# A change to a kernel

A Trainium2 kernel in raw Bass. Each change is traced through the code before it is run; then its result is given, and at the end why.

## The inputs

From the reference program:

~~~python
kernel_name = 'mk_xattn_ffn_d2_seqx_r8_b73f66'
~~~

The reference program's inputs, by name, type and shape:

~~~text
x: float32 [4, 512, 128]
ctx_1024: float32 [4, 154, 128]
mask_Bx1x1xS2_ik0: int32 [4, 1, 1, 154]
L0_xattn_ln1_w: float32 [128]
L0_xattn_ln1_b: float32 [128]
L0_xattn_ln2_w: float32 [128]
L0_xattn_ln2_b: float32 [128]
L0_xattn_Wq: float32 [128, 1024]
L0_xattn_Wkv: float32 [128, 2048]
L0_xattn_Wo: float32 [1024, 128]
L0_ffn_Wr: float32 [128, 8]
L0_ffn_br: float32 [8]
L0_ffn_Wd: float32 [8, 128, 16]
L0_ffn_bd: float32 [8, 16]
L0_ffn_Wu: float32 [8, 16, 128]
L0_ffn_bu: float32 [8, 128]
L1_xattn_Wq: float32 [128, 128]
L1_xattn_bq: float32 [128]
L1_xattn_Wk: float32 [128, 128]
L1_xattn_bk: float32 [128]
L1_xattn_Wv: float32 [128, 128]
L1_xattn_bv: float32 [128]
L1_xattn_Wo: float32 [128, 128]
L1_xattn_bo: float32 [128]
L1_ffn_router_w: float32 [128, 8]
L1_ffn_w1: float32 [8, 128, 352]
L1_ffn_v1: float32 [8, 128, 352]
L1_ffn_w2: float32 [8, 352, 128]
L1_ffn_bias: float32 [128]
~~~

## The kernel

This version passes the check below. Parts that the changes do not touch are left out, as marked.

~~~python
from contextlib import ExitStack
import numpy as np
import concourse.bass as bass
from concourse import mybir
F32 = mybir.dt.float32
F32R = mybir.dt.float32r
BF16 = mybir.dt.bfloat16
I32 = mybir.dt.int32
ALU = mybir.AluOpType
ACT = mybir.ActivationFunctionType
AX = mybir.AxisListType
P = 128
B, S, D = 4, 512, 128
C = 154
CT = C - P
TOK = B * S
NT = TOK // P
QT = S // P
H0, DH0 = 16, 64
PAIRS = H0 // 2
KV0 = C + S
NK = -(-KV0 // P)
KT = NK - 1
KTAIL = KV0 - KT * P
TAIL = KT * P
KC, KO, KH = 334, 332, 333
KW = TAIL + 32
KX = TAIL + 64
E = 8
R = 16
F = 352
H1, DH1 = 16, 8
G1 = 4
F_TILES = [(j * P, min(P, F - j * P)) for j in range(-(-F // P))]
NF = len(F_TILES)
EPS = 1e-5
NEG = -1.0e9
UNITS0 = PAIRS * B
STEPS = UNITS0 * QT
UNITS = 2 * B
LN = QT + 2
N_FIRST = 5
N_PARAMS = 12
GH = 4
UNITS1 = B * GH
TAILS = G1 * CT
def constants():
    p = np.arange(P)
    ident = np.eye(P, dtype=np.float32)
# ... lines 50 to 66 left out
C_IDENT, C_DIM, C_EXP, C_SEL, C_GROUP = 0, P, 2 * P, 2 * P + E, 3 * P + E
C_LOW, C_FIXED, C_PLACE = C_GROUP + G1, C_GROUP + G1 + 2, C_GROUP + G1 + 4
C_ALL = C_PLACE + P
def rounds_of(s):
    u, n = divmod(s, QT)
    if u + 1 >= UNITS0:
        return None
    return [("q", u + 1, 0), ("k", u + 1, 0), ("k", u + 1, 1), ("v", u + 1, 0)][n]
def side_of(s):
    u, n = divmod(s, QT)
    b, i = divmod(u, PAIRS)
    if n == QT - 1:
        return ("vt", u + 1, 0) if u + 1 < UNITS0 else None
    if b > 0 and (i, n) in ((1, 1), (1, 2), (2, 0), (2, 1)):
        return "wo", b - 1, ((1, 1), (1, 2), (2, 0), (2, 1)).index((i, n))
    if b + 1 < B and (i, n) == (3, 0):
        return "xt", b + 1, 0
    return None
def build(nc, a, out):
    with ExitStack() as ctx:
        def sb(name, shape, dt=F32):
            return ctx.enter_context(nc.sbuf_tensor(name, shape, dt))
        def sem(name):
            return ctx.enter_context(nc.semaphore(name))
        ps = ctx.enter_context(nc.psum_tensor("ps", [P, 8, 512], F32))
        flat_ps = ps[:].rearrange("p b k -> p (b k)")
        consts = sb("consts", [P, C_ALL])
        ident = consts[:, C_IDENT:C_IDENT + P]
# ... lines 95 to 106 left out
        sd = sb("sd", [P, B * LN])
        rstd = sb("rstd", [P, B * LN])
        ctxT = sb("ctxT", [P, B, C])
        kvc = sb("kvc", [P, B, C])
        cols = sb("cols", [P, 5])
        rows = sb("rows", [P, 2, D])
        wd = sb("wd", [P, E, R])
# ... lines 114 to 119 left out
        wo0 = sb("wo0", [P, PAIRS, D])
        ws = sb("ws", [P, PAIRS, 2, 3, P], F32R)
        kvf = sb("kvf", [P, KX])
        kvh = sb("kvh", [P, 2, KX], F32R)
        kvl = sb("kvl", [P, 2, KX], F32R)
        qk = sb("qk", [P, 2, 2, S + KV0 + 2], F32R)
        qh, ql = qk[:, 0, :, 0:S], qk[:, 1, :, 0:S]
        kh, kl = qk[:, 0, :, S:S + KV0], qk[:, 1, :, S:S + KV0]
        v0 = sb("v0", [P, 3, NK, P])
        v_own = sb("v_own", [DH0, P])
        prob = sb("prob", [P, 3, 2, KV0])
        prob_tail = sb("prob_tail", [P, 3, DH0])
        nmax = sb("nmax", [P, 3, 2])
        den = sb("den", [P, 3, 2])
        rdn = sb("rdn", [P, 3, 2])
        pT = sb("pT", [P, 2, 2 * KT + 2, S])
        inv = sb("inv", [P, 3, P])
        big = sb("big", [P, 2, PAIRS, S])
        lg = sb("lg", [P, NT, E])
        gate = sb("gate", [P, NT, E])
        g2 = sb("g2", [P, NT, E])
        eq = sb("eq", [P, NT, E])
        hot = sb("hot", [P, NT, E])
        wgt = sb("wgt", [P, NT, E])
        red = sb("red", [P, NT])
        wsum = sb("wsum", [P, NT])
        flat_big = pT[:].rearrange("p s k q -> p (s k q)")
        used = {"n": 0}
        def carve(*shape):
            n = int(np.prod(shape))
            v = flat_big[:, used["n"]:used["n"] + n]
            used["n"] += n
            names = "abcd"[:len(shape)]
            if len(shape) == 1:
                return v
            return v.rearrange(f"p ({' '.join(names)}) -> p {' '.join(names)}", **dict(zip(names, shape)))
        used["n"] = (2 * KT + 2) * S
        ctx_in = carve(B, 2, D)
        ctxn = carve(B, 2, D)
        mask_r = carve(B, C).bitcast(I32)
        valid_r = carve(B, C)
        wraw = big[:, 1, :, 0:3 * P].rearrange("p j (k m) -> p j k m", k=3)
        used["n"] = 0
        probm = carve(2, G1, S)
        probt = carve(2, S)
        vm = carve(GH, D)
        vt = carve(GH, D)
# ... lines 167 to 193 left out
        mask_i = sb("mask_i", [P, B], I32)
        mask_t = sb("mask_t", [P, B], I32)
        wT = flat_big[0:E, 0:TOK]
        flat_big0 = big[:, 0, :, :].rearrange("p j q -> p (j q)")
        xnT = flat_big0[:, 0:TOK]
        acc = flat_big0[:, TOK:2 * TOK].rearrange("p (t d) -> p t d", t=NT)
        hidden = flat_big[:, TOK:2 * TOK]
        used["n"] = 0
        gg = carve(NF, S)
# ... lines 203 to 208 left out
        wcol = sb("wcol", [P, 2, NT])
        names = """x_first x_rest ctx_loaded first_params params_loaded mask_loaded w_loaded
            expert_even expert_odd dve_step pool_step var_ready sd_ready lat_ready
            ct_done ct_act ct_dve xt0_done kvf_ready kv_split ws_split
            pr_done side_done wo_added q_lo k_lo hi_done v_act v_dve
            s_done m_done e_done r_done n_done t0_done t1_done t2_done ev0 ev1 ev2 pv_done o_done
            wo_last x1_done ln_ready xt_done xnT_done logits_done logit_ready gate_exp hT_done h_gelu
# ... lines 216 to 223 left out
        from_one = {"act": ["gelu_done"],
                    "dve": ["x3_done", "o1_done", "h_done", "acc_done"]}
        def link(eng, ins):
            dve_n[0] += 1
            ins.then_inc(s["dve_step"], 1)
            eng.wait_ge(s["dve_step"], dve_n[0])
        pr_no = {("q", 0, 0): 0, ("k", 0, 0): 1, ("k", 0, 1): 2, ("v", 0, 0): 3}
        side_no = {("vt", 0, 0): 0}
        for step in range(STEPS):
            if rounds_of(step) is not None:
                pr_no[rounds_of(step)] = len(pr_no)
            if side_of(step) is not None:
                side_no[side_of(step)] = len(side_no)
        pr_order, side_order = list(pr_no), list(side_no)
        def wait_taken(eng, kind, w, c):
            name, n = {"q": ("q_lo", w + 1), "k": ("k_lo", 2 * w + c + 1), "v": ("v_act", w + 1), "vt": ("v_dve", w + 1),
                       "wo": ("wo_added", QT * w + c + 1), "xt": ("kvf_ready", w + 1)}[kind]
            eng.wait_ge(s[name], n)
        def scores_view(h):
            return flat_ps[:, 1024 * h:1024 * h + 1026].rearrange("p (c k) -> p c k", c=2)[:, :, 0:KH]
        T0, T1, PVB, PR = 4, 5, 6, 7
        CN, CI = [T1, 0, 2, T0], [PVB, 1, 3, PVB]
        block = ctx.enter_context(nc.Block())
        @block.sync
        def _(sp):
            m = a["mask_Bx1x1xS2_ik0"].rearrange("b o u c -> (b o u) c")
            xs = a["x"].rearrange("b (t p) d -> p (b t) d", p=P)
            c = a["ctx_1024"]
            sp.dma_start(x[:, 0:QT, :], xs[:, 0:QT, :]).then_inc(s["x_first"], 16)
            sp.dma_start(ctx_in[:, :, 0, :], c[:, 0:P, :].rearrange("b p d -> p b d")).then_inc(s["ctx_loaded"], 16)
            sp.dma_start(ctx_in[0:CT, :, 1, :], c[:, P:C, :].rearrange("b p d -> p b d")).then_inc(s["ctx_loaded"], 16)
            params = [(consts[:], a["shape_consts"])]
            for n, name in enumerate(["L0_xattn_ln1_w", "L0_xattn_ln1_b", "L0_xattn_ln2_w", "L0_xattn_ln2_b",
                                      "L0_ffn_bd"]):
                src = a[name] if len(a[name].shape) == 1 else a[name].rearrange("e r -> (e r)")
                params.append((cols[:, n:n + 1], src.rearrange("(p o) -> p o", o=1)))
            for n, name in enumerate(["L1_xattn_bo", "L1_ffn_bias"]):
                params.append((rows[:, n, :], a[name].partition_broadcast(P)))
            params.append((wd[:], a["L0_ffn_Wd"].rearrange("e d r -> d e r")))
            params.append((wu[:], a["L0_ffn_Wu"].rearrange("e r d -> (e r) d")))
            params.append((wr0[:], a["L0_ffn_Wr"]))
            params.append((wr1[:], a["L1_ffn_router_w"]))
            params.append((br[:], a["L0_ffn_br"].partition_broadcast(P)))
            params.append((bu[:], a["L0_ffn_bu"]))
            params.append((wo1[:], a["L1_xattn_Wo"]))
            params.append((b_slots[:], a["b_slots"]))
            params.append((wo0[:], a["L0_xattn_Wo"].rearrange("(j p) d -> p j d", p=P)))
            for dst, src in params[:N_FIRST]:
                sp.dma_start(dst, src).then_inc(s["first_params"], 16)
            assert len(params) == N_FIRST + N_PARAMS
            sp.dma_start(x[:, QT:NT, :], xs[:, QT:NT, :]).then_inc(s["x_rest"], 16)
            sp.dma_start(mask_r, m.rearrange("b c -> (b c)").partition_broadcast(P)
                         .rearrange("p (b c) -> p b c", b=B)).then_inc(s["mask_loaded"], 16)
            sp.dma_start(mask_i[:], a["mask_by_key"][0:P, :]).then_inc(s["mask_loaded"], 16)
            sp.wait_ge(s["pool_step"], 1)
            for g in range(G1):
                sp.dma_start(mask_t[CT * g:CT * (g + 1), :], a["mask_by_key"][P:C, :]).then_inc(s["mask_loaded"], 16)
            for dst, src in params[N_FIRST:]:
                sp.dma_start(dst, src).then_inc(s["params_loaded"], 16)
            w1, v1, w2 = a["L1_ffn_w1"], a["L1_ffn_v1"], a["L1_ffn_w2"]
            def load_expert(e, par, name):
                sp.dma_start(we1[:, par, 0, :], w1[bass.ds(e, 1), :, :].rearrange("e d f -> d (e f)")).then_inc(s[name], 16)
                sp.dma_start(we1[:, par, 1, :], v1[bass.ds(e, 1), :, :].rearrange("e d f -> d (e f)")).then_inc(s[name], 16)
                for j, (f0, fn) in enumerate(F_TILES):
                    sp.dma_start(we2[0:fn, par, j, :],
                                 w2[bass.ds(e, 1), f0:f0 + fn, :].rearrange("e f d -> f (e d)")).then_inc(s[name], 16)
            sp.wait_ge(s["wo_last"], QT)
            for dst, src in ((wq1, a["Wq_slots"]), (wk1, a["Wk_slots"]), (wv1h, a["Wv_heads"]),
                             (tails, a["tail_consts"].rearrange("p (h m) -> p h m", h=GH + 1)),
                             (bv1, a["bv_heads"].partition_broadcast(P).rearrange("p (h m) -> p h m", h=GH))):
                sp.dma_start(dst, src).then_inc(s["second_loaded"], 16)
            load_expert(0, 0, "expert_even")
            load_expert(1, 1, "expert_odd")
            with sp.Fori(1, E // 2) as it:
                sp.wait_ge(s["down_done"], it * (2 * B) - B)
                load_expert(it * 2, 0, "expert_even")
                sp.wait_ge(s["down_done"], it * (2 * B))
                load_expert(it * 2 + 1, 1, "expert_odd")
            o = out.rearrange("b (t p) d -> p (b t) d", p=P)
            for c in range(B):
                sp.wait_ge(s["acc_done"], 1 + (E - 1) * B + c + 1)
                sp.dma_start(o[:, QT * c:QT * (c + 1), :], acc[:, QT * c:QT * (c + 1), :]).then_inc(s["out_stored"], 16)
            sp.wait_ge(s["out_stored"], 16 * B)
        @block.tensor
        def _(pe):
            mm = nc.tensor.matmul
            tr = nc.tensor.transpose
            def context_transposes(b):
                if b == B - 1:
                    pe.wait_ge(s["kvf_ready"], 1)
                    pe.wait_ge(s["ct_act"], 1)
                for src, bank in ((ctxn, CN[b]), (ctx_in, CI[b])):
                    tr(ps[:, bank, 0:P], src[:, b, 0, :], ident)
                    last = tr(ps[:, bank, P:C], src[0:CT, b, 1, :], ident[0:CT, 0:CT])
                last.then_inc(s["ct_done"], 1)
            def three_pass(o, w_high, w_low, x_high, x_low):
                mm(o, w_high, x_high, start=True, stop=False)
                mm(o, w_high, x_low, start=False, stop=False)
                return mm(o, w_low, x_high, start=False, stop=True)
            def projection(kind, w, c):
                b, pair = divmod(w, PAIRS)
                n = pr_no[kind, w, c]
                if n > 0:
                    wait_taken(pe, *pr_order[n - 1])
                if pair == 0 and kind == "q":
                    pe.wait_ge(s["kv_split"], 2 * b + 2)
                if b == 0 and kind == "q":
                    pe.wait_ge(s["ws_split"], 3 * pair + 3)
                xh, xl = kvh[:, b % 2, :], kvl[:, b % 2, :]
                if kind == "q":
                    last = three_pass(ps[:, PR, :], ws[:, pair, 0, 0, :], ws[:, pair, 1, 0, :], xh[:, C:KV0], xl[:, C:KV0])
                elif kind == "k":
                    k = slice(0, KC) if c == 0 else slice(KC, KV0)
                    last = three_pass(ps[:, PR, 0:k.stop - k.start], ws[:, pair, 0, 1, :], ws[:, pair, 1, 1, :],
                                      xh[:, k], xl[:, k])
                else:
                    for t in range(QT):
                        k = slice(t * P, (t + 1) * P)
                        last = three_pass(ps[:, PR, k], xh[:, k], xl[:, k], ws[:, pair, 0, 2, :], ws[:, pair, 1, 2, :])
                last.then_inc(s["pr_done"], 1)
            def side(kind, w, c):
                n = side_no[kind, w, c]
                if n > 0:
                    wait_taken(pe, *side_order[n - 1])
                if kind == "vt":
                    b, pair = divmod(w, PAIRS)
                    xh, xl = kvh[:, b % 2, :], kvl[:, b % 2, :]
                    k, kx = slice(QT * P, TAIL), slice(TAIL, KX)
                    wh, wl = ws[:, pair, 0, 2, :], ws[:, pair, 1, 2, :]
                    three_pass(ps[:, T1, 0:P], xh[:, k], xl[:, k], wh, wl)
                    last = three_pass(ps[0:DH0, T1, P:2 * P], xh[:, kx], xl[:, kx], wh, wl)
                elif kind == "wo":
                    if c == 0:
                        pe.wait_ge(s["params_loaded"], 16 * N_PARAMS)
                    pe.wait_ge(s["o_done"], PAIRS * (w + 1))
                    for j in range(PAIRS):
                        last = mm(ps[:, T1, 0:P], big[:, w % 2, j, c * P:(c + 1) * P], wo0[:, j, :],
                                  start=(j == 0), stop=(j == PAIRS - 1))
                else:
                    for t in range(QT):
                        last = tr(ps[:, T1, t * P:(t + 1) * P], xn[:, QT * w + t, :], ident)
                last.then_inc(s["side_done"], 1)
            def scores(t):
                u, n = divmod(t, QT)
                if n == 0:
                    pe.wait_ge(s["q_lo"], u + 1)
                    pe.wait_ge(s["k_lo"], 2 * u + 2)
                if t == 0:
                    pe.wait_ge(s["ct_dve"], B)
                    pe.wait_ge(s["ct_act"], B)
                q = slice(n * P, (n + 1) * P)
                for i, (qs, ks) in enumerate(((qh, kh), (ql, kh), (qh, kl))):
                    for c in range(2):
# ... lines 377 to 384 left out
            def turn_four(t, h):
                pe.wait_ge(s["e_done"], 2 * t + h + 1)
                if h == 0 and t > 0:
                    pe.wait_ge(s["ev2"], t)
                if h == 1 and t > 0:
                    pe.wait_ge(s["ev1"], t)
                for k in range(QT):
                    last = tr(ps[:, T0 + h, k * P:(k + 1) * P], prob[:, t % 3, h, k * P:(k + 1) * P], ident)
                last.then_inc(s["t1_done" if h else "t0_done"], 1)
            def turn_rest(t):
# ... lines 395 to 398 left out
                tr(ps[0:DH0, T0, 2 * P:3 * P], prob_tail[:, t % 3, :], ident)
                tr(ps[:, T0, 3 * P:4 * P], inv[:, t % 3, :], ident).then_inc(s["t2_done"], 1)
            def pv(u, part):
                if part == 0:
                    pe.wait_ge(s["ev0"], QT * u + QT)
                    pe.wait_ge(s["ev1"], QT * u + QT)
                    pe.wait_ge(s["v_act"], u + 1)
                    pe.wait_ge(s["v_dve"], u + 1)
                    if u > 0:
                        pe.wait_ge(s["o_done"], u)
                if part == 2:
                    pe.wait_ge(s["ev2"], QT * u + QT)
                for k in ((0, 1), (2,), (3, 4), (5,))[part]:
                    for h in range(2):
                        i = QT * h + k if k < QT else (2 * QT + h if k == QT else 2 * KT)
                        last = mm(ps[DH0 * h:DH0 * h + DH0, PVB, :], v0[:, u % 3, k, DH0 * h:DH0 * h + DH0],
                                  pT[:, u % 2, i, :], start=(k == 0), stop=(k == KT))
                if part == 3:
                    last.then_inc(s["pv_done"], 1)
            pe.wait_ge(s["first_params"], 16 * N_FIRST)
            pe.wait_ge(s["lat_ready"], 1)
            for t in range(QT):
                last = tr(ps[:, T0, t * P:(t + 1) * P], xn[:, t, :], ident)
            last.then_inc(s["xt0_done"], 1)
            context_transposes(0)
            projection("q", 0, 0)
            projection("k", 0, 0)
            projection("k", 0, 1)
            pe.wait_ge(s["lat_ready"], 2)
            for b in range(1, B):
                context_transposes(b)
            projection("v", 0, 0)
            pe.wait_ge(s["ct_dve"], 1)
            pe.wait_ge(s["ct_act"], 1)
            side("vt", 0, 0)
            for t in range(STEPS + QT + 1):
                if t < STEPS:
                    scores(t)
# ... lines 437 to 443 left out
                    pv((t - 1) // QT - 1, (t - 1) % QT)
                if 1 <= t <= STEPS:
                    turn_four(t - 1, 0)
                    if t == 1:
                        wait_taken(pe, "vt", 0, 0)
                    if side_of(t - 1) is not None:
                        wait_taken(pe, *side_of(t - 1))
                    turn_four(t - 1, 1)
                if t < STEPS and rounds_of(t) is not None:
                    projection(*rounds_of(t))
            pe.wait_ge(s["o_done"], UNITS0)
            for t in range(QT):
                for j in range(PAIRS):
                    last = mm(ps[:, t, 0:P], big[:, (B - 1) % 2, j, t * P:(t + 1) * P], wo0[:, j, :],
                              start=(j == 0), stop=(j == PAIRS - 1))
                last.then_inc(s["wo_last"], 1)
            def transpose_xn(stage, c):
                pe.wait_ge(s["ln_ready"], B * stage + c + 1)
                for t in range(QT):
                    last = nc.tensor.transpose(ps[:, 4 + c, t * P:(t + 1) * P], xn[:, QT * c + t, :], ident)
                last.then_inc(s["xt_done"], 1)
# ... lines 465 to 673 left out
        def _(act):
            cp = nc.scalar.copy
            af = nc.scalar.activation
            for n, name in enumerate(["L0_xattn_Wq", "L0_xattn_Wkv", "L0_xattn_Wkv"]):
                src = a[name][:, H0 * DH0 * (n // 2):H0 * DH0 * (n // 2 + 1)].rearrange("d (j m) -> d j m", j=PAIRS)
                act.dma_start(wraw[:, :, n, :], src).then_inc(s["w_loaded"], 16)
            for n in from_one["act"]:
                act.sem_inc(s[n], 1)
            root_n = [0]
            def roots(first=0, past=NT):
                root_n[0] += 1
                act.wait_ge(s["var_ready"], root_n[0])
                af(sd[:, first:past], mv[:, first:past, 1], ACT.Sqrt).then_inc(s["sd_ready"], 1)
            def context(b):
                act.wait_ge(s["ct_done"], b + 1)
                cp(ctxT[:, b, :], ps[:, CI[b], 0:C]).then_inc(s["ct_act"], 1)
            def high(kind, w, c):
                act.wait_ge(s["pr_done"], pr_no[kind, w, c] + 1)
                if kind == "q":
                    cp(qh[:, w % 2, :], ps[:, PR, :]).then_inc(s["hi_done"], 1)
                elif kind == "k":
                    k = slice(0, KC) if c == 0 else slice(KC, KV0)
                    cp(kh[:, w % 2, k], ps[:, PR, 0:k.stop - k.start]).then_inc(s["hi_done"], 1)
                else:
                    cp(v0[:, w % 3, 0:QT, :], ps[:, PR, :].rearrange("p (t m) -> p t m", t=QT)).then_inc(s["v_act"], 1)
            def exps(t, h):
                act.wait_ge(s["m_done"], 2 * t + h + 1)
                if t > 2 and h == 0:
# ... lines 702 to 704 left out
            def keep_four(t):
# ... lines 706 to 709 left out
                cp(pT[:, u % 2, 0:QT, n * P:(n + 1) * P],
                   ps[:, T0, :].rearrange("p (k q) -> p k q", k=QT)).then_inc(s["ev0"], 1)
            def keep_rest(t):
                u, n = divmod(t, QT)
                act.wait_ge(s["t2_done"], t + 1)
                cp(pT[:, u % 2, 2 * QT:2 * KT + 2, n * P:(n + 1) * P],
                   ps[:, T0, :].rearrange("p (k q) -> p k q", k=4)).then_inc(s["ev2"], 1)
            roots(0, LN)
            context(0)
            roots(LN, B * LN)
            high("q", 0, 0)
            high("k", 0, 0)
            high("k", 0, 1)
            for b in range(1, B):
                context(b)
            high("v", 0, 0)
            for t in range(STEPS + 2):
                if t > 1:
                    keep_rest(t - 2)
# ... lines 729 to 858 left out
        def _(dve):
# ... lines 860 to 869 left out
            def inverse(first, past):
                dve.wait_ge(s["sd_ready"], ln_n[0] + 1)
                ln_n[0] += 1
                link(dve, v.reciprocal(rstd[:, first:past], sd[:, first:past]))
            def apply(t, src, dst):
                p = src.shape[0]
                return ts(dst, src, mv[0:p, t, 0:1], rstd[0:p, t:t + 1], ALU.subtract, ALU.mult)
# ... lines 877 to 887 left out
            def sources(b):
                return ([(LN * b + t, x[:, QT * b + t, :], xn[:, QT * b + t, :]) for t in range(QT)]
                        + [(LN * b + QT, ctx_in[:, b, 0, :], ctxn[:, b, 0, :]),
                           (LN * b + QT + 1, ctx_in[0:CT, b, 1, :], ctxn[0:CT, b, 1, :])])
            def first_stats(*batches):
                moments([(i, src) for b in batches for i, src, _ in sources(b)])
                var = mv[:, LN * batches[0]:LN * (batches[-1] + 1), 1].rearrange("p (b t) -> p b t", t=LN)
                ts(var[:, :, 0:QT], var[:, :, 0:QT], 1.0 + EPS, EPS * EPS, ALU.mult, ALU.add)
                ts(var[:, :, QT:LN], var[:, :, QT:LN], EPS, None, ALU.add).then_inc(s["var_ready"], 1)
            def first_apply(*batches):
                inverse(LN * batches[0], LN * (batches[-1] + 1))
                for b in batches:
                    for i, src, dst in sources(b):
                        ins = apply(i, src, dst)
                ins.then_inc(s["lat_ready"], 1)
            for n in from_one["dve"]:
                dve.sem_inc(s[n], 1)
# ... lines 905 to 909 left out
            def masks():
                dve.wait_ge(s["mask_loaded"], 16 * 6)
                tc(valid_m[:, 0, :], mask_i[:])
                tc(valid_m[:, 1, :], mask_t[:])
                link(dve, tc(valid_r, mask_r))
                ts(valid_m[:], valid_m[:], 0.0, None, ALU.not_equal)
                link(dve, ts(valid_r, valid_r, 0.0, None, ALU.not_equal))
                link(dve, rd(any_valid[:], valid_r, AX.X, ALU.max))
                for k in range(2):
                    ts(mcol[:, :, 2 * k], valid_m[:, k, :], 1.0 / DH1 ** 0.5, None, ALU.mult)
                    ts(mcol[:, :, 2 * k + 1], valid_m[:, k, :], -NEG, NEG, ALU.mult, ALU.add)
                link(dve, ts(valid_r[0:1], valid_r[0:1], -NEG, NEG, ALU.mult, ALU.add))
                for k in range(2):
                    tt(mcol[:, :, 2 * k + 1], mcol[:, :, 2 * k + 1], any_valid[:], ALU.mult)
                link(dve, tc(neg_row[:], valid_r[0:1]))
            def latents_out(b, bank):
                if b > 0:
                    dve.wait_ge(s["kv_split"], 2 * b)
                return ts(kvf[:, 0:S], ps[:, bank, :], cols[:, 2:3], cols[:, 3:4], ALU.mult, ALU.add)
            def context_out(b):
                dve.wait_ge(s["ct_done"], b + 1)
                ts(kvc[:, b, :], ps[:, CN[b], 0:C], cols[:, 0:1], cols[:, 1:2],
                   ALU.mult, ALU.add).then_inc(s["ct_dve"], 1)
            def low(kind, w, c):
                if kind == "v":
                    return
                i = 3 * w + {"q": 1, "k": 2 + c}[kind]
                dve.wait_ge(s["hi_done"], i)
                if kind == "q":
                    tt(ql[:, w % 2, :], ps[:, PR, :], qh[:, w % 2, :].bitcast(F32), ALU.subtract).then_inc(s["q_lo"], 1)
                else:
                    k = slice(0, KC) if c == 0 else slice(KC, KV0)
                    tt(kl[:, w % 2, k], ps[:, PR, 0:k.stop - k.start], kh[:, w % 2, k].bitcast(F32),
                       ALU.subtract).then_inc(s["k_lo"], 1)
            def side_out(kind, w, c):
                dve.wait_ge(s["side_done"], side_no[kind, w, c] + 1)
                if kind == "vt":
                    tc(v0[:, w % 3, QT, :], ps[:, T1, 0:P])
                    tt(v0[0:DH0, w % 3, KT, :], ps[0:DH0, T1, P:2 * P], v_own[:], ALU.mult).then_inc(s["v_dve"], 1)
                elif kind == "wo":
                    tt(x[:, QT * w + c, :], x[:, QT * w + c, :], ps[:, T1, 0:P], ALU.add).then_inc(s["wo_added"], 1)
                else:
                    latents_out(w, T1).then_inc(s["kvf_ready"], 1)
            def take_max(t, h):
                dve.wait_ge(s["s_done"], 2 * t + h + 1)
                rd(nmax[:, t % 3, h:h + 1], scores_view(h), AX.XY, ALU.max, negate=True).then_inc(s["m_done"], 1)
            def invert(t):
                dve.wait_ge(s["e_done"], 2 * t + 2)
                v.reciprocal(rdn[:, t % 3, :], den[:, t % 3, :]).then_inc(s["r_done"], 1)
            def keep_other_four(t):
                u, n = divmod(t, QT)
                dve.wait_ge(s["t1_done"], t + 1)
                if n == 0 and u > 1:
                    dve.wait_ge(s["pv_done"], u - 1)
                tc(pT[:, u % 2, QT:2 * QT, n * P:(n + 1) * P],
                   ps[:, T1, :].rearrange("p (k q) -> p k q", k=QT)).then_inc(s["ev1"], 1)
            def head_out(u):
                b, pair = divmod(u, PAIRS)
                dve.wait_ge(s["pv_done"], u + 1)
                tt(big[:, b % 2, pair, :], ps[:, PVB, :], pT[:, u % 2, 2 * KT + 1, :], ALU.mult).then_inc(s["o_done"], 1)
            dve.wait_ge(s["x_first"], 16)
            dve.wait_ge(s["ctx_loaded"], 32)
            first_stats(0)
            first_apply(0)
            dve.wait_ge(s["first_params"], 16 * N_FIRST)
            dve.wait_ge(s["xt0_done"], 1)
            latents_out(0, T0).then_inc(s["kvf_ready"], 1)
            context_out(0)
            dve.wait_ge(s["x_rest"], 16)
            first_stats(1, 2, 3)
            tc(identb[:], ident)
            tc(neg_place[:], consts[0:1, C_PLACE:C_PLACE + P])
            first_apply(1, 2, 3)
            masks()
            low("q", 0, 0)
            low("k", 0, 0)
            low("k", 0, 1)
            for b in range(1, B):
                context_out(b)
            side_out("vt", 0, 0)
            for t in range(STEPS + QT + 1):
                if t < STEPS:
                    take_max(t, 0)
# ... lines 993 to 998 left out
                    keep_other_four(t - 1)
                if t < STEPS:
                    invert(t)
                if t > QT and (t - 1) % QT == QT - 1:
                    head_out((t - 1) // QT - 1)
            dve.wait_ge(s["params_loaded"], 16 * N_PARAMS)
            tt(b_slots[:], b_slots[:], fixed_rows.unsqueeze(2).broadcast_to([P, 2, GH]),
               ALU.add).then_inc(s["b_slots_done"], 1)
            norm_x(0)
            norm_x(1)
# ... lines 1009 to 1184 left out
        def _(pool):
# ... lines 1186 to 1192 left out
            def split_weights(pair):
                raw = wraw[:, pair, :, :]
                g.tensor_scalar(raw[:, 0, :], raw[:, 0, :], 1.0 / DH0 ** 0.5, None, ALU.mult).then_inc(s["ws_split"], 1)
                pool.wait_ge(s["ws_split"], 3 * pair + 1)
                g.tensor_copy(ws[:, pair, 0, :, :], raw).then_inc(s["ws_split"], 1)
                pool.wait_ge(s["ws_split"], 3 * pair + 2)
                g.tensor_tensor(ws[:, pair, 1, :, :], raw, ws[:, pair, 0, :, :].bitcast(F32),
                                ALU.subtract).then_inc(s["ws_split"], 1)
            def split_kv(b):
                pool.wait_ge(s["kvf_ready"], b + 1)
                pool.wait_ge(s["ct_dve"], b + 1)
                parts = ((slice(0, C), kvc[:, b, :]), (slice(C, KV0), kvf[:, 0:S]),
                         (slice(KW, KW + KTAIL), kvf[:, S - KTAIL:S]))
                for cols_of, src in parts:
                    ins = g.tensor_copy(kvh[:, b % 2, cols_of], src)
                ins.then_inc(s["kv_split"], 1)
                pool.wait_ge(s["kv_split"], 2 * b + 1)
                for cols_of, src in parts:
                    ins = g.tensor_tensor(kvl[:, b % 2, cols_of], src, kvh[:, b % 2, cols_of].bitcast(F32), ALU.subtract)
                ins.then_inc(s["kv_split"], 1)
            def tails_and_sums(t):
                if t > 2:
                    pool.wait_ge(s["t2_done"], t - 2)
                for h in range(2):
                    pool.wait_ge(s["e_done"], 2 * t + h + 1)
                    g.tensor_copy(prob_tail[:, t % 3, 32 * h:32 * h + KTAIL],
                                  prob[:, t % 3, h, TAIL:KV0]).then_inc(s["n_done"], 1)
                pool.wait_ge(s["r_done"], t + 1)
                g.tensor_copy(inv[:, t % 3, :].rearrange("p (h d) -> p h d", h=2),
                              rdn[:, t % 3, :].unsqueeze(2).broadcast_to([P, 2, DH0])).then_inc(s["n_done"], 1)
            pool.wait_ge(s["w_loaded"], 48)
            split_weights(0)
            split_kv(0)
            split_weights(1)
            for t in range(STEPS):
                u, n = divmod(t, QT)
                tails_and_sums(t)
                if n == 1 and u + 2 < PAIRS:
                    split_weights(u + 2)
                if n == 2 and u % PAIRS == 3 and u + PAIRS < UNITS0:
                    split_kv(u // PAIRS + 1)
            def context1(b):
                if not (isinstance(b, int) and b == 0):
                    pool.wait_ge(s["kv1_proj"], GH * b)
                src = ctxT[:, bass.ds(b, 1), :].rearrange("p b c -> p (b c)")
                g.tensor_copy(cT[:, 0:P], src[:, 0:P])
# ... lines 1239 to 1281 left out
_INS = ["x", "ctx_1024", "mask_Bx1x1xS2_ik0", "L0_xattn_ln1_w", "L0_xattn_ln1_b", "L0_xattn_ln2_w", "L0_xattn_ln2_b",
# ... lines 1283 to 1293 left out
def kernel(**inputs):
# ... lines 1295 to 1306 left out
    args = {n[3:-5]: nc.dram_tensor(n, v.shape, mybir.dt.from_np(v.dtype), kind="ExternalInput").ap()
            for n, v in arrays.items()}
    out = nc.dram_tensor("out_0_dram", (B, S, D), F32, kind="ExternalOutput").ap()
# ... lines 1310 to 1313 left out
~~~

## The check

Each version is built for the chip and then run in the instruction-level simulator with its race detector on. The run must end, and the outputs must be finite and agree with the reference within bounds. A version can fail by a data race, a semaphore race, a deadlock, NaN or inf, wrong values, a read of memory that it has not written, or a refusal by the build. The simulator fills memory that was never written with NaN and refuses most reads of bytes that still belong to an earlier tile.

## Change 1, to the kernel above

~~~diff
--- before.py
+++ after.py
@@ -36,6 +36,10 @@
 EPS = 1e-5
 NEG = -1.0e9
 UNITS0 = PAIRS * B
+VP = 4
+VN = VP * P
+GROUPS = UNITS0 // VP
+RING = 12
 STEPS = UNITS0 * QT
 UNITS = 2 * B
 LN = QT + 2
@@ -67,20 +71,32 @@
 C_IDENT, C_DIM, C_EXP, C_SEL, C_GROUP = 0, P, 2 * P, 2 * P + E, 3 * P + E
 C_LOW, C_FIXED, C_PLACE = C_GROUP + G1, C_GROUP + G1 + 2, C_GROUP + G1 + 4
 C_ALL = C_PLACE + P
+def values_of(s):
+    u, n = divmod(s, QT)
+    g, i = divmod(u, VP)
+    if g == 0 and s < QT:
+        return (("v", 0, QT - 1) if n == QT - 1 else None), ("v", 0, s if s < QT - 1 else QT)
+    if s == QT:
+        return None, ("v", 0, KT)
+    if n == QT - 1 and i > 0 and g + 1 < GROUPS:
+        return ("v", g + 1, i - 1), ("v", g + 1, i + 2)
+    return None, None
 def rounds_of(s):
     u, n = divmod(s, QT)
+    if n == QT - 1:
+        return values_of(s)[0]
     if u + 1 >= UNITS0:
         return None
-    return [("q", u + 1, 0), ("k", u + 1, 0), ("k", u + 1, 1), ("v", u + 1, 0)][n]
+    return [("q", u + 1, 0), ("k", u + 1, 0), ("k", u + 1, 1)][n]
 def side_of(s):
     u, n = divmod(s, QT)
     b, i = divmod(u, PAIRS)
-    if n == QT - 1:
-        return ("vt", u + 1, 0) if u + 1 < UNITS0 else None
+    if values_of(s)[1] is not None:
+        return values_of(s)[1]
     if b > 0 and (i, n) in ((1, 1), (1, 2), (2, 0), (2, 1)):
         return "wo", b - 1, ((1, 1), (1, 2), (2, 0), (2, 1)).index((i, n))
-    if b + 1 < B and (i, n) == (3, 0):
-        return "xt", b + 1, 0
+    if b + 1 < B and (i, n) in ((2, 2), (3, 0)):
+        return ("ct" if n else "xt"), b + 1, 0
     return None
 def build(nc, a, out):
     with ExitStack() as ctx:
@@ -107,7 +123,7 @@
         sd = sb("sd", [P, B * LN])
         rstd = sb("rstd", [P, B * LN])
         ctxT = sb("ctxT", [P, B, C])
-        kvc = sb("kvc", [P, B, C])
+        kvc = sb("kvc", [P, C])
         cols = sb("cols", [P, 5])
         rows = sb("rows", [P, 2, D])
         wd = sb("wd", [P, E, R])
@@ -125,7 +141,7 @@
         qk = sb("qk", [P, 2, 2, S + KV0 + 2], F32R)
         qh, ql = qk[:, 0, :, 0:S], qk[:, 1, :, 0:S]
         kh, kl = qk[:, 0, :, S:S + KV0], qk[:, 1, :, S:S + KV0]
-        v0 = sb("v0", [P, 3, NK, P])
+        v0 = sb("v0", [P, 2, NK, VN])
         v_own = sb("v_own", [DH0, P])
         prob = sb("prob", [P, 3, 2, KV0])
         prob_tail = sb("prob_tail", [P, 3, DH0])
@@ -134,7 +150,7 @@
         rdn = sb("rdn", [P, 3, 2])
         pT = sb("pT", [P, 2, 2 * KT + 2, S])
         inv = sb("inv", [P, 3, P])
-        big = sb("big", [P, 2, PAIRS, S])
+        big = sb("big", [P, RING, S])
         lg = sb("lg", [P, NT, E])
         gate = sb("gate", [P, NT, E])
         g2 = sb("g2", [P, NT, E])
@@ -158,7 +174,8 @@
         ctxn = carve(B, 2, D)
         mask_r = carve(B, C).bitcast(I32)
         valid_r = carve(B, C)
-        wraw = big[:, 1, :, 0:3 * P].rearrange("p j (k m) -> p j k m", k=3)
+        wraw = big[:].rearrange("p j q -> p (j q)")[:, (RING * S - PAIRS * 3 * P):].rearrange(
+            "p (j k m) -> p j k m", j=PAIRS, k=3)
         used["n"] = 0
         probm = carve(2, G1, S)
         probt = carve(2, S)
@@ -194,9 +211,9 @@
         mask_i = sb("mask_i", [P, B], I32)
         mask_t = sb("mask_t", [P, B], I32)
         wT = flat_big[0:E, 0:TOK]
-        flat_big0 = big[:, 0, :, :].rearrange("p j q -> p (j q)")
-        xnT = flat_big0[:, 0:TOK]
-        acc = flat_big0[:, TOK:2 * TOK].rearrange("p (t d) -> p t d", t=NT)
+        flat_big0 = big[:].rearrange("p j q -> p (j q)")
+        xnT = flat_big0[:, 2 * TOK:3 * TOK]
+        acc = flat_big0[:, 0:TOK].rearrange("p (t d) -> p t d", t=NT)
         hidden = flat_big[:, TOK:2 * TOK]
         used["n"] = 0
         gg = carve(NF, S)
@@ -209,7 +226,7 @@
         wcol = sb("wcol", [P, 2, NT])
         names = """x_first x_rest ctx_loaded first_params params_loaded mask_loaded w_loaded
             expert_even expert_odd dve_step pool_step var_ready sd_ready lat_ready
-            ct_done ct_act ct_dve xt0_done kvf_ready kv_split ws_split
+            ct_done ct_taken xt0_done kvf_ready kv_split ws_split
             pr_done side_done wo_added q_lo k_lo hi_done v_act v_dve
             s_done m_done e_done r_done n_done t0_done t1_done t2_done ev0 ev1 ev2 pv_done o_done
             wo_last x1_done ln_ready xt_done xnT_done logits_done logit_ready gate_exp hT_done h_gelu
@@ -227,22 +244,23 @@
             dve_n[0] += 1
             ins.then_inc(s["dve_step"], 1)
             eng.wait_ge(s["dve_step"], dve_n[0])
-        pr_no = {("q", 0, 0): 0, ("k", 0, 0): 1, ("k", 0, 1): 2, ("v", 0, 0): 3}
-        side_no = {("vt", 0, 0): 0}
+        pr_no = {("q", 0, 0): 0, ("k", 0, 0): 1, ("k", 0, 1): 2}
+        side_no, v_no, v_taken = {}, {}, {"v_act": 0, "v_dve": 0}
         for step in range(STEPS):
-            if rounds_of(step) is not None:
-                pr_no[rounds_of(step)] = len(pr_no)
-            if side_of(step) is not None:
-                side_no[side_of(step)] = len(side_no)
+            for r, numbers, name in ((rounds_of(step), pr_no, "v_act"), (side_of(step), side_no, "v_dve")):
+                if r is not None:
+                    numbers[r] = len(numbers)
+                    if r[0] == "v":
+                        v_taken[name] += 1
+                        v_no[r] = (name, v_taken[name])
         pr_order, side_order = list(pr_no), list(side_no)
         def wait_taken(eng, kind, w, c):
-            name, n = {"q": ("q_lo", w + 1), "k": ("k_lo", 2 * w + c + 1), "v": ("v_act", w + 1), "vt": ("v_dve", w + 1),
-                       "wo": ("wo_added", QT * w + c + 1), "xt": ("kvf_ready", w + 1)}[kind]
+            name, n = {"q": ("q_lo", w + 1), "k": ("k_lo", 2 * w + c + 1), "v": v_no.get((kind, w, c)),
+                       "wo": ("wo_added", QT * w + c + 1), "xt": ("kvf_ready", w + 1), "ct": ("ct_taken", w + 1)}[kind]
             eng.wait_ge(s[name], n)
         def scores_view(h):
             return flat_ps[:, 1024 * h:1024 * h + 1026].rearrange("p (c k) -> p c k", c=2)[:, :, 0:KH]
         T0, T1, PVB, PR = 4, 5, 6, 7
-        CN, CI = [T1, 0, 2, T0], [PVB, 1, 3, PVB]
         block = ctx.enter_context(nc.Block())
         @block.sync
         def _(sp):
@@ -308,20 +326,27 @@
         def _(pe):
             mm = nc.tensor.matmul
             tr = nc.tensor.transpose
-            def context_transposes(b):
-                if b == B - 1:
-                    pe.wait_ge(s["kvf_ready"], 1)
-                    pe.wait_ge(s["ct_act"], 1)
-                for src, bank in ((ctxn, CN[b]), (ctx_in, CI[b])):
-                    tr(ps[:, bank, 0:P], src[:, b, 0, :], ident)
-                    last = tr(ps[:, bank, P:C], src[0:CT, b, 1, :], ident[0:CT, 0:CT])
-                last.then_inc(s["ct_done"], 1)
+            def context_transposes(b, bank):
+                for k, src in enumerate((ctxn, ctx_in)):
+                    tr(ps[:, bank, 160 * k:160 * k + P], src[:, b, 0, :], ident)
+                    last = tr(ps[:, bank, 160 * k + P:160 * k + C], src[0:CT, b, 1, :], ident[0:CT, 0:CT])
+                return last
+            def values(g, kt, bank):
+                b, pair = divmod(g * VP, PAIRS)
+                pairs = slice(pair, pair + VP)
+                if g > 1 and kt == 0:
+                    pe.wait_ge(s["pv_done"], VP * (g - 1))
+                if b == 0:
+                    pe.wait_ge(s["ws_split"], 3 * (pair + VP))
+                k = slice(kt * P, (kt + 1) * P) if kt < KT else slice(TAIL, KX)
+                return three_pass(ps[0:k.stop - k.start, bank, :].rearrange("p (j m) -> p j m", j=VP),
+                                  kvh[:, b % 2, k], kvl[:, b % 2, k], ws[:, pairs, 0, 2, :], ws[:, pairs, 1, 2, :])
             def three_pass(o, w_high, w_low, x_high, x_low):
                 mm(o, w_high, x_high, start=True, stop=False)
                 mm(o, w_high, x_low, start=False, stop=False)
                 return mm(o, w_low, x_high, start=False, stop=True)
             def projection(kind, w, c):
-                b, pair = divmod(w, PAIRS)
+                b, pair = divmod(w, PAIRS) if kind != "v" else (0, 0)
                 n = pr_no[kind, w, c]
                 if n > 0:
                     wait_taken(pe, *pr_order[n - 1])
@@ -337,28 +362,24 @@
                     last = three_pass(ps[:, PR, 0:k.stop - k.start], ws[:, pair, 0, 1, :], ws[:, pair, 1, 1, :],
                                       xh[:, k], xl[:, k])
                 else:
-                    for t in range(QT):
-                        k = slice(t * P, (t + 1) * P)
-                        last = three_pass(ps[:, PR, k], xh[:, k], xl[:, k], ws[:, pair, 0, 2, :], ws[:, pair, 1, 2, :])
+                    last = values(w, c, PR)
                 last.then_inc(s["pr_done"], 1)
             def side(kind, w, c):
                 n = side_no[kind, w, c]
                 if n > 0:
                     wait_taken(pe, *side_order[n - 1])
-                if kind == "vt":
-                    b, pair = divmod(w, PAIRS)
-                    xh, xl = kvh[:, b % 2, :], kvl[:, b % 2, :]
-                    k, kx = slice(QT * P, TAIL), slice(TAIL, KX)
-                    wh, wl = ws[:, pair, 0, 2, :], ws[:, pair, 1, 2, :]
-                    three_pass(ps[:, T1, 0:P], xh[:, k], xl[:, k], wh, wl)
-                    last = three_pass(ps[0:DH0, T1, P:2 * P], xh[:, kx], xl[:, kx], wh, wl)
+                if kind == "v":
+                    last = values(w, c, T1)
                 elif kind == "wo":
                     if c == 0:
                         pe.wait_ge(s["params_loaded"], 16 * N_PARAMS)
                     pe.wait_ge(s["o_done"], PAIRS * (w + 1))
                     for j in range(PAIRS):
-                        last = mm(ps[:, T1, 0:P], big[:, w % 2, j, c * P:(c + 1) * P], wo0[:, j, :],
+                        last = mm(ps[:, T1, 0:P], big[:, (PAIRS * w + j) % RING, c * P:(c + 1) * P], wo0[:, j, :],
                                   start=(j == 0), stop=(j == PAIRS - 1))
+                elif kind == "ct":
+                    pe.wait_ge(s["lat_ready"], w + 1)
+                    last = context_transposes(w, T1)
                 else:
                     for t in range(QT):
                         last = tr(ps[:, T1, t * P:(t + 1) * P], xn[:, QT * w + t, :], ident)
@@ -368,9 +389,6 @@
                 if n == 0:
                     pe.wait_ge(s["q_lo"], u + 1)
                     pe.wait_ge(s["k_lo"], 2 * u + 2)
-                if t == 0:
-                    pe.wait_ge(s["ct_dve"], B)
-                    pe.wait_ge(s["ct_act"], B)
                 q = slice(n * P, (n + 1) * P)
                 for i, (qs, ks) in enumerate(((qh, kh), (ql, kh), (qh, kl))):
                     for c in range(2):
@@ -402,16 +420,16 @@
                 if part == 0:
                     pe.wait_ge(s["ev0"], QT * u + QT)
                     pe.wait_ge(s["ev1"], QT * u + QT)
-                    pe.wait_ge(s["v_act"], u + 1)
-                    pe.wait_ge(s["v_dve"], u + 1)
                     if u > 0:
                         pe.wait_ge(s["o_done"], u)
                 if part == 2:
                     pe.wait_ge(s["ev2"], QT * u + QT)
                 for k in ((0, 1), (2,), (3, 4), (5,))[part]:
+                    if u % VP == 0:
+                        wait_taken(pe, "v", u // VP, k)
                     for h in range(2):
                         i = QT * h + k if k < QT else (2 * QT + h if k == QT else 2 * KT)
-                        last = mm(ps[DH0 * h:DH0 * h + DH0, PVB, :], v0[:, u % 3, k, DH0 * h:DH0 * h + DH0],
+                        last = mm(ps[DH0 * h:DH0 * h + DH0, PVB, :], v0[:, u // VP % 2, k, P * (u % VP) + DH0 * h:P * (u % VP) + DH0 * h + DH0],
                                   pT[:, u % 2, i, :], start=(k == 0), stop=(k == KT))
                 if part == 3:
                     last.then_inc(s["pv_done"], 1)
@@ -420,17 +438,12 @@
             for t in range(QT):
                 last = tr(ps[:, T0, t * P:(t + 1) * P], xn[:, t, :], ident)
             last.then_inc(s["xt0_done"], 1)
-            context_transposes(0)
+            context_transposes(0, T1).then_inc(s["ct_done"], 1)
             projection("q", 0, 0)
             projection("k", 0, 0)
             projection("k", 0, 1)
-            pe.wait_ge(s["lat_ready"], 2)
-            for b in range(1, B):
-                context_transposes(b)
-            projection("v", 0, 0)
-            pe.wait_ge(s["ct_dve"], 1)
-            pe.wait_ge(s["ct_act"], 1)
-            side("vt", 0, 0)
+            pe.wait_ge(s["kvf_ready"], 1)
+            pe.wait_ge(s["ct_taken"], 1)
             for t in range(STEPS + QT + 1):
                 if t < STEPS:
                     scores(t)
@@ -444,8 +457,6 @@
                     pv((t - 1) // QT - 1, (t - 1) % QT)
                 if 1 <= t <= STEPS:
                     turn_four(t - 1, 0)
-                    if t == 1:
-                        wait_taken(pe, "vt", 0, 0)
                     if side_of(t - 1) is not None:
                         wait_taken(pe, *side_of(t - 1))
                     turn_four(t - 1, 1)
@@ -454,7 +465,7 @@
             pe.wait_ge(s["o_done"], UNITS0)
             for t in range(QT):
                 for j in range(PAIRS):
-                    last = mm(ps[:, t, 0:P], big[:, (B - 1) % 2, j, t * P:(t + 1) * P], wo0[:, j, :],
+                    last = mm(ps[:, t, 0:P], big[:, (UNITS0 - PAIRS + j) % RING, t * P:(t + 1) * P], wo0[:, j, :],
                               start=(j == 0), stop=(j == PAIRS - 1))
                 last.then_inc(s["wo_last"], 1)
             def transpose_xn(stage, c):
@@ -684,9 +695,6 @@
                 root_n[0] += 1
                 act.wait_ge(s["var_ready"], root_n[0])
                 af(sd[:, first:past], mv[:, first:past, 1], ACT.Sqrt).then_inc(s["sd_ready"], 1)
-            def context(b):
-                act.wait_ge(s["ct_done"], b + 1)
-                cp(ctxT[:, b, :], ps[:, CI[b], 0:C]).then_inc(s["ct_act"], 1)
             def high(kind, w, c):
                 act.wait_ge(s["pr_done"], pr_no[kind, w, c] + 1)
                 if kind == "q":
@@ -695,7 +703,7 @@
                     k = slice(0, KC) if c == 0 else slice(KC, KV0)
                     cp(kh[:, w % 2, k], ps[:, PR, 0:k.stop - k.start]).then_inc(s["hi_done"], 1)
                 else:
-                    cp(v0[:, w % 3, 0:QT, :], ps[:, PR, :].rearrange("p (t m) -> p t m", t=QT)).then_inc(s["v_act"], 1)
+                    cp(v0[:, w % 2, c, :], ps[:, PR, :]).then_inc(s["v_act"], 1)
             def exps(t, h):
                 act.wait_ge(s["m_done"], 2 * t + h + 1)
                 if t > 2 and h == 0:
@@ -715,14 +723,10 @@
                 cp(pT[:, u % 2, 2 * QT:2 * KT + 2, n * P:(n + 1) * P],
                    ps[:, T0, :].rearrange("p (k q) -> p k q", k=4)).then_inc(s["ev2"], 1)
             roots(0, LN)
-            context(0)
             roots(LN, B * LN)
             high("q", 0, 0)
             high("k", 0, 0)
             high("k", 0, 1)
-            for b in range(1, B):
-                context(b)
-            high("v", 0, 0)
             for t in range(STEPS + 2):
                 if t > 1:
                     keep_rest(t - 2)
@@ -894,11 +898,9 @@
                 var = mv[:, LN * batches[0]:LN * (batches[-1] + 1), 1].rearrange("p (b t) -> p b t", t=LN)
                 ts(var[:, :, 0:QT], var[:, :, 0:QT], 1.0 + EPS, EPS * EPS, ALU.mult, ALU.add)
                 ts(var[:, :, QT:LN], var[:, :, QT:LN], EPS, None, ALU.add).then_inc(s["var_ready"], 1)
-            def first_apply(*batches):
-                inverse(LN * batches[0], LN * (batches[-1] + 1))
-                for b in batches:
-                    for i, src, dst in sources(b):
-                        ins = apply(i, src, dst)
+            def first_apply(b):
+                for i, src, dst in sources(b):
+                    ins = apply(i, src, dst)
                 ins.then_inc(s["lat_ready"], 1)
             for n in from_one["dve"]:
                 dve.sem_inc(s[n], 1)
@@ -926,10 +928,11 @@
                 if b > 0:
                     dve.wait_ge(s["kv_split"], 2 * b)
                 return ts(kvf[:, 0:S], ps[:, bank, :], cols[:, 2:3], cols[:, 3:4], ALU.mult, ALU.add)
-            def context_out(b):
-                dve.wait_ge(s["ct_done"], b + 1)
-                ts(kvc[:, b, :], ps[:, CN[b], 0:C], cols[:, 0:1], cols[:, 1:2],
-                   ALU.mult, ALU.add).then_inc(s["ct_dve"], 1)
+            def context_out(b, bank):
+                if b > 0:
+                    dve.wait_ge(s["kv_split"], 2 * b)
+                ts(kvc[:], ps[:, bank, 0:C], cols[:, 0:1], cols[:, 1:2], ALU.mult, ALU.add)
+                tc(ctxT[:, b, :], ps[:, bank, 160:160 + C]).then_inc(s["ct_taken"], 1)
             def low(kind, w, c):
                 if kind == "v":
                     return
@@ -943,11 +946,16 @@
                        ALU.subtract).then_inc(s["k_lo"], 1)
             def side_out(kind, w, c):
                 dve.wait_ge(s["side_done"], side_no[kind, w, c] + 1)
-                if kind == "vt":
-                    tc(v0[:, w % 3, QT, :], ps[:, T1, 0:P])
-                    tt(v0[0:DH0, w % 3, KT, :], ps[0:DH0, T1, P:2 * P], v_own[:], ALU.mult).then_inc(s["v_dve"], 1)
+                if kind == "v" and c < KT:
+                    tc(v0[:, w % 2, c, :], ps[:, T1, :]).then_inc(s["v_dve"], 1)
+                elif kind == "v":
+                    tt(v0[0:DH0, w % 2, KT, :].rearrange("p (j m) -> p j m", j=VP),
+                       ps[0:DH0, T1, :].rearrange("p (j m) -> p j m", j=VP),
+                       v_own[:].unsqueeze(1).broadcast_to([DH0, VP, P]), ALU.mult).then_inc(s["v_dve"], 1)
                 elif kind == "wo":
                     tt(x[:, QT * w + c, :], x[:, QT * w + c, :], ps[:, T1, 0:P], ALU.add).then_inc(s["wo_added"], 1)
+                elif kind == "ct":
+                    context_out(w, T1)
                 else:
                     latents_out(w, T1).then_inc(s["kvf_ready"], 1)
             def take_max(t, h):
@@ -964,29 +972,26 @@
                 tc(pT[:, u % 2, QT:2 * QT, n * P:(n + 1) * P],
                    ps[:, T1, :].rearrange("p (k q) -> p k q", k=QT)).then_inc(s["ev1"], 1)
             def head_out(u):
-                b, pair = divmod(u, PAIRS)
                 dve.wait_ge(s["pv_done"], u + 1)
-                tt(big[:, b % 2, pair, :], ps[:, PVB, :], pT[:, u % 2, 2 * KT + 1, :], ALU.mult).then_inc(s["o_done"], 1)
+                tt(big[:, u % RING, :], ps[:, PVB, :], pT[:, u % 2, 2 * KT + 1, :], ALU.mult).then_inc(s["o_done"], 1)
             dve.wait_ge(s["x_first"], 16)
             dve.wait_ge(s["ctx_loaded"], 32)
             first_stats(0)
+            inverse(0, LN)
             first_apply(0)
             dve.wait_ge(s["first_params"], 16 * N_FIRST)
             dve.wait_ge(s["xt0_done"], 1)
             latents_out(0, T0).then_inc(s["kvf_ready"], 1)
-            context_out(0)
+            dve.wait_ge(s["ct_done"], 1)
+            context_out(0, T1)
             dve.wait_ge(s["x_rest"], 16)
             first_stats(1, 2, 3)
             tc(identb[:], ident)
             tc(neg_place[:], consts[0:1, C_PLACE:C_PLACE + P])
-            first_apply(1, 2, 3)
-            masks()
+            inverse(LN, B * LN)
             low("q", 0, 0)
             low("k", 0, 0)
             low("k", 0, 1)
-            for b in range(1, B):
-                context_out(b)
-            side_out("vt", 0, 0)
             for t in range(STEPS + QT + 1):
                 if t < STEPS:
                     take_max(t, 0)
@@ -999,6 +1004,10 @@
                     keep_other_four(t - 1)
                 if t < STEPS:
                     invert(t)
+                if t % (QT * PAIRS) == 2 * QT and t + QT * PAIRS < STEPS:
+                    first_apply(t // (QT * PAIRS) + 1)
+                if t == 2 * QT + 1:
+                    masks()
                 if t > QT and (t - 1) % QT == QT - 1:
                     head_out((t - 1) // QT - 1)
             dve.wait_ge(s["params_loaded"], 16 * N_PARAMS)
@@ -1200,8 +1209,8 @@
                                 ALU.subtract).then_inc(s["ws_split"], 1)
             def split_kv(b):
                 pool.wait_ge(s["kvf_ready"], b + 1)
-                pool.wait_ge(s["ct_dve"], b + 1)
-                parts = ((slice(0, C), kvc[:, b, :]), (slice(C, KV0), kvf[:, 0:S]),
+                pool.wait_ge(s["ct_taken"], b + 1)
+                parts = ((slice(0, C), kvc[:]), (slice(C, KV0), kvf[:, 0:S]),
                          (slice(KW, KW + KTAIL), kvf[:, S - KTAIL:S]))
                 for cols_of, src in parts:
                     ins = g.tensor_copy(kvh[:, b % 2, cols_of], src)
@@ -1223,12 +1232,13 @@
             pool.wait_ge(s["w_loaded"], 48)
             split_weights(0)
             split_kv(0)
-            split_weights(1)
+            for pair in range(1, VP):
+                split_weights(pair)
             for t in range(STEPS):
                 u, n = divmod(t, QT)
                 tails_and_sums(t)
-                if n == 1 and u + 2 < PAIRS:
-                    split_weights(u + 2)
+                if t < PAIRS - VP:
+                    split_weights(VP + t)
                 if n == 2 and u % PAIRS == 3 and u + PAIRS < UNITS0:
                     split_kv(u // PAIRS + 1)
             def context1(b):
~~~

### Trace

1. Hunks in order.
- Constants: `VP`=4, `VN`=512, `GROUPS`=8, `RING`=12.
- `values_of`, `rounds_of`, `side_of`: V is produced per group of four pairs, and "ct" joins the side jobs on bank T1 (5).
- `kvc` shrinks to [P,154]; `v0` becomes [P,2,6,512]; `big` becomes [P,12,512].
- `wraw` takes `big` columns 3072..6143; `xnT` takes 4096..6143; `acc` takes 0..2047.
- Semaphores: `ct_act` and `ct_dve` become `ct_taken`; numbering uses `v_no`; `CN` and `CI` go.
- PE: `context_transposes(b, bank)`, `values`, `projection`, `side`, `scores`, `pv`, prologue, main loop, `wo_last`.
- ACT: `context` goes; `high` writes `v0[:, w % 2, c, :]`.
- DVE: `first_apply(b)` moves to t=8, 40, 72; `masks()` moves to t=9; `context_out`, `side_out`, `head_out` change.
- Pool: `split_kv` waits `ct_taken`; weights split earlier.

2. Space. Floats per partition: `v0` 2304→6144, `big` 8192→6144, `kvc` 616→154. The net is +1330 floats, 5320 bytes. Several allocations are in left-out lines, so no total can be formed.

3. Job tables. s=0,1,2 give side V tiles 0,1,2; s=3 gives round tile 3 and side tile 4; s=4 gives side tile 5. For the next group, i=1 gives tiles 0 and 3, i=2 gives 1 and 4, i=3 gives 2 and 5. All six are covered. "ct" falls at s=10, 42, 74 and "xt" at s=12, 44, 76, with no collision with "wo" at 37, 38, 40, 41. `pv(0,0)` runs at t=5, after the tiles are issued, and `wait_taken(pe, "v", u // VP, k)` covers each first use.

4. Is the matmul form legal? `values` gives 4×128 = 512 fp32 output columns, one bank. K is 128, and M is 128 or 64. The moving operand is `ws[:, pairs, 0, 2, :]`, 4×128, inside the limit of 512. `side_out` on DVE has one PSUM input and one SBUF input, also fine.

5. Could `v0` be overwritten early? Group 2 reuses slot 0 from s=23. Tile 3 goes out by `side` with no `pv_done` wait. Units 0..3 finish `pv` on PE at t=20, and matmuls complete in program order, so `side_done` at t=24 implies those reads are over. Tile 0 also waits `pv_done` ≥ 4. Closed.

6. Does group 2 have its kv split? `split_kv(1)` runs in Pool's t=14, after "ct" at 10 and "xt" at 12. `values` itself waits only `ws_split` and `pv_done`. A link through `n_done` would be in `turn_rest`, whose waits are left out. This stays undecided.

7. Ring. Batch 0 fills slots 0..7 and its "wo" ends at s=41; `head_out(12)` reuses slot 0 at t=56. Batch 1 ends at s=73; slot 8 returns with u=20 at t=88. Batch 2 ends at s=105; slot 4 returns with u=28 at t=120. DVE waits `side_done` for each "wo" earlier in its own program. `wo_last` reads slots 0..7, away from `xnT` in 8..11. The first writer of `acc` is partly in left-out lines. `wraw` occupies slots 6..11; the last split is at Pool t=3, while slot 6 is first written at t=28.

8. Waits at start. PE waits `ws_split` 12 for values at t=1, and Pool splits pairs 0..3 before its loop. `lat_ready` 2 is posted in DVE's t=8 and needed in PE's t=11. `ct_taken` 1 follows `ct_done` 1. No cycle appears.

9. The moved reads: who owns the bytes of `ctx_in`, `ctxn`, `mask_r`, `valid_r`? The diff leaves `flat_big = pT[:]...` and `used["n"] = (2 * KT + 2) * S` as they were. That start is 12×512 = 6144, exactly `pT[:, 1, 0, 0]`. So:
- `ctx_in` 6144..7167 is `pT[:,1,0:2,:]`.
- `ctxn` 7168..8191 is `pT[:,1,2:4,:]`.
- `mask_r` 8192..8807 is index 4 and the first 104 of index 5.
- `valid_r` 8808..9423 is the rest of index 5 and 208 of index 6.

10. When is `pT[:,1]` first used for probabilities? Unit 1, steps 4..7. `keep_four` writes indices 0..3 by ACT; `keep_other_four(4)` writes `pT[:, 1, 4:8, 0:128]` in DVE's t=5.
Before the change `masks()` with `dve.wait_ge(s["mask_loaded"], 16 * 6)` stood ahead of the loop, and all context transposes as well. Now that wait is at t=9.

11. Does anything else order the mask DMA before DVE's t=5 write? The DMA into `mask_r` increments only `mask_loaded`. DVE has waited for `x_first`, `ctx_loaded`, `first_params` and `x_rest`. Being on the same SP queue as `x_rest` does not help: SP issues the `x_rest` DMA before the one into `mask_r`. The printed PE, ACT and Pool waits up to t=5 do not name `mask_loaded` either. So the DMA write of `mask_r` and the DVE write of `pT[:,1,4,0:128]` hit the same bytes with nothing ordering them.

12. Further overlap. `masks()` at DVE t=9 writes `valid_r` over `pT[:,1,6,0:208]`, and PE reads index 6 for `pv(1,1)` (h=1, k=2) at t=10. DVE's nearest earlier posts, `ev1` 9 and `r_done` 10, precede `masks()`; the first post after it is `m_done` of step 10, and `pv` part 1 waits for none of these. That is a second unordered pair.

13. Values too. `first_apply(1)` at t=8 reads `ctx_in[:,1]`, that is `pT[:,1,0,256:512]`, now holding unit 1's transposed probabilities. `ctxn[:,1]` is written over index 2. `mask_r` at t=9 holds probability bits, so `valid_r` is wrong. Batches 1..3 would get false contexts, finite but wrong, even where accesses happened to be ordered.

14. Weighing. The aliasing faults hold on every schedule. The earliest is the missing `mask_loaded` order before `keep_other_four(4)`, and the `valid_r` write against `pv(1,1)` comes later; the wrong values would show only in the final comparison. With the race detector on, the forecast is a data race over `pT[:,1]`, with wrong outputs behind it.

Verdict before the run: it fails with a data race (chance of passing: 3 in 100).

### Result

The version failed with a data race.

~~~text
RaceCondition: Single-core race (core 0)
WRITE(pT) without proper synchronization with prior op WRITE(pT) that updates mask_loaded to 16, but this WRITE only waited on mask_loaded >= 0. The prior op is SDMA packets on HWDGE queue of SP (qSPDynamicHW) engines 0,1,2,3,4,5,6,7,8,9,10,11,12,13,14,15 (#9 on engine 0).
Prior Instruction I-61 :  SP DMACopy out=[dt.int32@pT_set+8192:[[12288, 128], [1, 616]]] in=[dt.int32@in_mask_Bx1x1xS2_ik0_dram_set:[[0, 128], [1, 616]]] queue=qSPDynamicHW mode=Copy oob_is_err=True cce_op=AluOpType.bypass single_packet=False ant_dge_precooked=True  update:S[mask_loaded]+=16
Current Instruction I-9416 : DVE TensorCopy wait:S[t1_done]>=5 out=[dt.float32@pT_set+8192:[[12288, 128], [512, 4], [1, 128]]] in=[dt.float32@ps_set+2560:[[4096, 128], [1, 512]]]  update:S[ev1]++1
~~~

## Trying a fix

Step 11 found this. I-61 is the DMA into `mask_r` (+8192, 616 wide); I-9416, waiting `t1_done` >= 5, is `keep_other_four(4)`. Repair: `masks()` before the loop, and late contexts outside `pT`, curing step 13 too: raw in gating tiles, normalised in transposed `xn` tiles.

~~~diff
--- before.py
+++ after.py
@@ -173,4 +173,12 @@
         ctx_in = carve(B, 2, D)
         ctxn = carve(B, 2, D)
+        raw_ctx = [v[:].rearrange("p t e -> p (t e)") for v in (lg, gate, g2, eq, hot, wgt)]
+        def context_tile(b, k, normal):
+            n = CT if k else P
+            if b == 0:
+                return (ctxn if normal else ctx_in)[0:n, 0, k, :]
+            if normal:
+                return xn[0:n, QT * (b - 1) + k, :]
+            return raw_ctx[2 * (b - 1) + k][0:n, :]
         mask_r = carve(B, C).bitcast(I32)
         valid_r = carve(B, C)
@@ -328,7 +336,7 @@
             tr = nc.tensor.transpose
             def context_transposes(b, bank):
-                for k, src in enumerate((ctxn, ctx_in)):
-                    tr(ps[:, bank, 160 * k:160 * k + P], src[:, b, 0, :], ident)
-                    last = tr(ps[:, bank, 160 * k + P:160 * k + C], src[0:CT, b, 1, :], ident[0:CT, 0:CT])
+                for k, normal in enumerate((True, False)):
+                    tr(ps[:, bank, 160 * k:160 * k + P], context_tile(b, 0, normal), ident)
+                    last = tr(ps[:, bank, 160 * k + P:160 * k + C], context_tile(b, 1, normal), ident[0:CT, 0:CT])
                 return last
             def values(g, kt, bank):
@@ -892,6 +900,5 @@
             def sources(b):
                 return ([(LN * b + t, x[:, QT * b + t, :], xn[:, QT * b + t, :]) for t in range(QT)]
-                        + [(LN * b + QT, ctx_in[:, b, 0, :], ctxn[:, b, 0, :]),
-                           (LN * b + QT + 1, ctx_in[0:CT, b, 1, :], ctxn[0:CT, b, 1, :])])
+                        + [(LN * b + QT + k, context_tile(b, k, False), context_tile(b, k, True)) for k in range(2)])
             def first_stats(*batches):
                 moments([(i, src) for b in batches for i, src, _ in sources(b)])
@@ -986,8 +993,13 @@
             context_out(0, T1)
             dve.wait_ge(s["x_rest"], 16)
+            for b in range(1, B):
+                for k in range(2):
+                    ins = tc(context_tile(b, k, False), ctx_in[0:(CT if k else P), b, k, :])
+            link(dve, ins)
             first_stats(1, 2, 3)
             tc(identb[:], ident)
             tc(neg_place[:], consts[0:1, C_PLACE:C_PLACE + P])
             inverse(LN, B * LN)
+            masks()
             low("q", 0, 0)
             low("k", 0, 0)
@@ -1007,6 +1019,4 @@
                 if t % (QT * PAIRS) == 2 * QT and t + QT * PAIRS < STEPS:
                     first_apply(t // (QT * PAIRS) + 1)
-                if t == 2 * QT + 1:
-                    masks()
                 if t > QT and (t - 1) % QT == QT - 1:
                     head_out((t - 1) // QT - 1)
~~~

Every DVE access to the staging bytes now precedes its first `m_done`, so no probability write meets them. Six gating tiles of 128 floats hold six raw context tiles, adding no space. `first_apply(b)` overwrites `xn` tiles whose transposes DVE has waited for. The main risks are a left-out early use of a gating tile, another left-out alias, and step 6's undecided order of the kv split before `values`. Those weigh moderately against passing. Chance of passing: 70 in 100.

The patched version passed the check.

The run confirms that the patched version passes, in the simulator and not on a chip. The patch cures the fault and keeps "ct" and the one-batch `kvc`. It gives up `masks()` inside the loop, so its work no longer overlaps the first steps, and adds six DVE copies. That the gating tiles lie unused until the last "ct" job has been read was a guess at left-out lines. No hunk was tested alone, and `values` still names no `kv_split` wait.

## Why change 1 failed

The rule that decides is the message's: a write must be ordered after the full completion of the DMA that wrote the same bytes earlier, here, for a DMA on SP's queue, by DVE's own wait or through another engine that waited. The Trainium skill's DMA page agrees that only the full completion increment shows landed data. Before the change, `masks()` and its wait stood ahead of the loop in DVE's program order.

A chip is harmed too. Even if the DMA lands early, the code makes DVE overwrite `mask_r` with probabilities in t=5 to t=8 and read it as masks in t=9.

The trace in hindsight. The forecast was right, for the right cause. Steps 9 to 11 decided it, down to the index in `pT[:,1]` and `keep_other_four(4)`.

Step 7 is false in "slot 6 is first written at t=28": `head_out(6)` runs at t=32; t=28 is `head_out(5)`, slot 5. Its conclusion stands.

Step 12's pair and step 13's wrong values never showed in a run, because the first race ended it. The patched version has neither: the masks are done before slot 1 is filled, and the late contexts have been copied out of it by then. Step 12 also leans on the left-out waits of `scores`.

The version ran, so step 2's space fits. Step 6's doubt about `split_kv(1)` concerns code the patched version keeps; its pass raises no objection in the simulator, while the waits in `turn_rest` remain unseen. Step 7 leaves the first writer of `acc` to left-out lines.

To carry over. When a change moves a consumer later, look up whether its source is carved from a buffer with another use, and compare the first write of that use with both the new read and the wait that moved with it.
